# A change to a kernel

A Trainium2 kernel in Tile for eight cores. Each change is traced through the code before it is run; then its result is given, and at the end why.

## The inputs

From the reference program:

~~~python
kernel_name = 'mk_xattn_ffn_d1_seqx_r4_634a4f'
~~~

The reference program's inputs, by name, type and shape, before any split over the cores:

~~~text
x: bfloat16 [8, 256, 512]
ctx_2048: bfloat16 [8, 256, 512]
L0_xattn_time_decay: bfloat16 [512]
L0_xattn_time_first: bfloat16 [512]
L0_ffn_gate_weight: bfloat16 [64, 512]
L0_ffn_Wg: bfloat16 [64, 352, 512]
L0_ffn_Wu: bfloat16 [64, 352, 512]
L0_ffn_Wd: bfloat16 [64, 512, 352]
L0_ffn_Sg: bfloat16 [704, 512]
L0_ffn_Su: bfloat16 [704, 512]
L0_ffn_Sd: bfloat16 [512, 704]
~~~

## The kernel

This version passes the check below.

~~~python
import numpy as np
from concourse import mybir
import concourse.bass as bass
from concourse.kernels.custom_comms.mesh import tile_mesh_einops_device
from concourse.libnrt import PhysicalAddress
from concourse.replica_groups import get_dma_mask_from_physical, logical_to_physical_core_id
bf = mybir.dt.bfloat16
f32 = mybir.dt.float32
i32 = mybir.dt.int32
u32 = mybir.dt.uint32
A = mybir.AluOpType
AF = mybir.ActivationFunctionType
AX = mybir.AxisListType
E8 = ("core_a", "core_b", "hbm")
RG = [list(range(8))]
NEG = -1e38
NT = 2048
DUM = 192
WKV_ORDER = (
        "kk1G kk2V kk0G P2V s2V P0V kk3G f2r2A s0G P3V dm2V P1V dr2A f22A f1r0V dm0V f1r2A d22A de2A s3G s1V B2V f2r0A n2a2G "
        "d20A dr0A dm3V f20A de0A dm1V ev2G f12A As2V dr1A d23A ev0G As0V de1A d21A f10A B0V f1r1A n2a0G den2G dn22V ev1V ev3G "
        "ln2A f11A ex2A dr3A f2r1A t10V t12G n2b2G de3A den0V f21A B1V *19 dn20G f1r3A ln0A n2c2G As1V den1V x12V f13A n2b0G ex0A "
        "f2r3A n2a1G B3V dn21V As3V den3V t11G f23A n2c0G ln1A n2b1V x10V t13V ex1A n2c1V x1b2A dn23G n2a3G x1l2V x11G x1b0A "
        "x1b1G mm2P *1 x1l1G n2b3V x1l0V mm0P *1 ln3A ex3A n2c3V x13V mm1P *1 x1b3V x1l3V mm3P "
)
def input_shard_spec():
    return {
        "x": (E8, None, None),
        "ctx_2048": (E8, None, None),
        "L0_ffn_Wg": (E8, None, None),
        "L0_ffn_Wu": (E8, None, None),
        "L0_ffn_Wd": (E8, None, None),
    }
def _const_table():
    r = np.arange(128)
    R, e, h = r // 16, (r // 2) % 8, r % 2
    j = 2 * R + h
    mprev = ((e[:, None] == e[None, :]) & (j[:, None] < j[None, :])).astype(np.float32)
    esel = (e[:, None] == np.arange(8)[None, :]).astype(np.float32)
    cols = np.stack([e * 4096.0, np.where(j == 15, (e + 1) * 4096.0, 0.0), h * 8.0 + R], 1)
    q = np.arange(16)
    p = (q[None, :] % 2) * 96 + r[:, None]
    m191 = (p == 191).astype(np.float32)
    sdum = np.where(m191 > 0, NT + DUM - 1, 0)
    return np.concatenate([mprev, esel, cols, p, m191, sdum, 1 - m191], 1).astype(np.float32)
def kernel(tc, ins, outs):
    nc = tc.nc
    x, ctx = ins["x"], ins["ctx_2048"]
    Wg, Wu, Wd = ins["L0_ffn_Wg"], ins["L0_ffn_Wu"], ins["L0_ffn_Wd"]
    Sg, Su, Sd = ins["L0_ffn_Sg"], ins["L0_ffn_Su"], ins["L0_ffn_Sd"]
    gate, td, tf = ins["L0_ffn_gate_weight"], ins["L0_xattn_time_decay"], ins["L0_xattn_time_first"]
    out = outs[0]
    V, S, G, PE = nc.vector, nc.scalar, nc.gpsimd, nc.tensor
    with (
        tc.tile_pool(name="c", bufs=1) as cp,
        tc.tile_pool(name="w", bufs=1) as wp,
        tc.tile_pool(name="dram", bufs=1, space=bass.MemoryType.DRAM) as dp,
        tc.tile_pool(name="ps", bufs=1, space=bass.MemoryType.PSUM) as pp,
        tc.tile_pool(name="r", bufs=2) as rp,
    ):
        kpc = tc.tile_pool(name="k", bufs=1)
        kp = kpc.__enter__()
        def ps(tag, bufs, shape, dt=f32):
            return pp.tile(shape, dt, tag=tag, bufs=bufs, name=f"ps{tag}")
        def after(later, earlier):
            tc.add_manual_dep(later if isinstance(later, mybir.Instruction) else later.ins, earlier.ins.name,
                              mybir.DependencyInfo(mybir.DependencyClass.NoSync, mybir.DependencyReason.DATA), reason="queue order")
        def exchange(out_ap, in_ap, stream, behind=None, trail=None, sizes=None, **pattern):
            with tc.collective(replica_groups=RG, shared_outs=[out_ap], sems=1, stream=stream) as cc:
                if behind is not None:
                    after(cc.barrier_signals[0], behind)
                inc = cc.remote_dma_broadcast_einops(out_ap, in_ap, remote_sem=cc.sems[0], sizes=sizes, **pattern)
                if trail is not None:
                    after(cc.triggers[-1], trail)
                cc.wait_inc(cc.sems[0], inc, acquire=[out_ap])
            return cc.triggers[-1]
        class Line:
            def __init__(self):
                self.last = None
            def __call__(self, i):
                if self.last is not None:
                    after(i, self.last)
                self.last = i
                return i
        class Queue:
            gate = last = None
            def group(self):
                self.gate = self.last
            def _put(self, i):
                if self.gate is not None:
                    after(i, self.gate)
                self.last = i
                return i
            def matmul(self, *a, **k):
                return self._put(nc.tensor.matmul(*a, **k))
            def transpose(self, *a, **k):
                return self._put(nc.tensor.transpose(*a, **k))
        PQ = Queue()
        PA = lambda shape, dt=f32: ps("A", 3, shape, dt)
        PT = lambda shape, dt=f32: ps("T", 1, shape, dt)
        PL = lambda shape, dt=f32: ps("L", 2, shape, dt)
        PO = lambda shape, dt=f32: ps("O", 2, shape, dt)
        S.preload_act_table_set("natural_log_exp_and_others")
        xT = cp.tile([128, 4, 256], bf, name="xT")
        vT = cp.tile([128, 4, 256], bf, name="vT")
        gTb = cp.tile([128, 4, 64], bf, name="gTb")
        nc.sync.dma_start_transpose(out=xT[:], in_=x[0, :, :])
        nc.sync.dma_start_transpose(out=vT[:], in_=ctx[0, :, :])
        nc.sync.dma_start_transpose(out=gTb[:], in_=gate[:, :])
        wu8 = cp.tile([8, 128], bf, name="wu8")
        S.dma_start(out=wu8[0:4, :], in_=td.rearrange("(k p) -> k p", p=128))
        S.dma_start(out=wu8[4:8, :], in_=tf.rearrange("(k p) -> k p", p=128))
        tab = nc.inline_tensor(_const_table(), name="xconst")
        NCOL = 128 + 8 + 3 + 64
        ct = cp.tile([128, NCOL], f32, name="ct")
        S.dma_start(out=ct[:], in_=tab[:, :])
        esel, ecol = ct[:, 128:136], ct[:, 136:139]
        pcon, m191, sdum, n191 = (ct[0:96, 139 + 16 * i:155 + 16 * i] for i in range(4))
        ones = cp.tile([128, 128], bf, name="ones")
        V.memset(ones[:], 1.0)
        onem = cp.tile([128, 128], bf, name="onem")
        V.memset(onem[:], 1.0 / 512)
        ident = cp.tile([128, 128], bf, name="ident")
        G.affine_select(out=ident[:], in_=ones[:], compare_op=A.is_equal, fill=0.0, base=0, pattern=[[-1, 128]], channel_multiplier=1)
        triu = cp.tile([128, 128], bf, name="triu")
        G.affine_select(out=triu[:], in_=ones[:], compare_op=A.is_ge, fill=0.0, base=0, pattern=[[1, 128]], channel_multiplier=-1)
        rho = cp.tile([128, 8, 192], f32, name="rho")
        G.iota(rho[:], pattern=[[4096, 8], [1, 192]], base=0, channel_multiplier=0, allow_small_or_imprecise_dtypes=True)
        mprev = cp.tile([128, 128], bf, name="mprev")
        G.tensor_copy(out=mprev[:], in_=ct[:, 0:128])
        eselb = cp.tile([128, 8], bf, name="eselb")
        G.tensor_copy(out=eselb[:], in_=esel)
        epsT = cp.tile([128, 1], f32, name="epsT")
        V.memset(epsT[:], 1e-5)
        yp = dp.tile([NT + DUM, 512], bf, name="yp")
        old = dp.tile([8, 512], bf, name="old")
        hd = dp.tile([NT + DUM, 512], bf, name="hd")
        sgT = wp.tile([128, 4, 704], bf, name="sgT")
        suT = wp.tile([128, 4, 704], bf, name="suT")
        sdT = wp.tile([128, 6, 512], bf, name="sdT")
        nc.sync.dma_start_transpose(out=sgT[:], in_=Sg[:, :])
        nc.sync.dma_start_transpose(out=suT[:], in_=Su[:, :])
        nc.sync.dma_start_transpose(out=sdT[:, 0:5, :], in_=Sd[:, 0:640])
        nc.sync.dma_start_transpose(out=sdT[:, 5:6, :], in_=Sd[:, 576:704])
        wgT = [wp.tile([128, 4, 2, 352], bf, name=f"wg{e}") for e in range(4)]
        wuT = [wp.tile([128, 4, 2, 352], bf, name=f"wu{e}") for e in range(4)]
        wdT = [wp.tile([128, 3, 2, 512], bf, name=f"wd{e}") for e in range(4)]
        load_q = Line()
        def load(send, behind=None):
            i = load_q(send())
            if behind is not None:
                tc.add_manual_dep(i.ins, behind.ins.name, mybir.DependencyInfo(mybir.DependencyClass.Sync, mybir.DependencyReason.DATA), reason="order of the DMA queue")
        def pair(i, parts=1):
            sends = []
            for w, W in ((wgT[i], Wg), (wuT[i], Wu)):
                n = 2 // parts
                for e in range(0, 2, n):
                    sends.append((w[:, :, e:e + n, :], W[2 * i + e:2 * i + e + n].rearrange("e m c -> (e m) c")))
            es = slice(2 * i, 2 * i + 2)
            wd = Wd[es].rearrange("e c m -> (e c) m")
            sends += [(wdT[i][:, 0:2], wd[:, 0:256]), (wdT[i][:, 2:3], wd[:, 224:352])]
            return [(lambda dst=dst, src=src: nc.sync.dma_start_transpose(out=dst.rearrange("p k e m -> p k (e m)"), in_=src)) for dst, src in sends]
        zt = cp.tile([128, 1024], bf, name="zt")
        V.memset(zt[:], 0.0)
        dummy = lambda d: lambda: nc.sync.dma_start(out=d[NT:NT + DUM, :].rearrange("(p k) c -> p (k c)", p=96), in_=zt[0:96, :])
        zero = lambda i: lambda: nc.sync.dma_start(out=yp[i * 256:(i + 1) * 256, :].rearrange("(p k) c -> p (k c)", p=128), in_=zt[:])
        for send in pair(0) + [dummy(hd)] + pair(1)[0:1]:
            load(send)
        vq, sq_, gq, pq = Line(), Line(), Line(), Line()
        kk = kp.tile([128, 4, 256], f32, name="kk")
        xc = kp.tile([128, 4, 256], f32, name="xc")
        sq = kp.tile([128, 4, 256], bf, name="sq")
        rs = kp.tile([128, 256], f32, name="rs")
        mp = PA([128, 256])
        for k in range(4):
            pq(PE.matmul(mp[:], lhsT=onem[:], rhs=xT[:, k, :], start=(k == 0), stop=(k == 3)))
        wups = PL([128, 8], bf)
        pq(PE.transpose(wups[:], wu8[:], ident[0:8, 0:8]))
        wu = cp.tile([128, 8], f32, name="wu")
        nw = cp.tile([128, 4], f32, name="nw")
        nu = cp.tile([128, 4], f32, name="nu")
        gmp = PL([128, 64])
        for k in range(4):
            pq(PE.matmul(gmp[:], lhsT=onem[:], rhs=gTb[:, k, :], start=(k == 0), stop=(k == 3)))
        vp = PA([128, 256])
        for k in range(4):
            vq(V.tensor_tensor(out=xc[:, k, :], in0=xT[:, k, :], in1=mp[:], op=A.subtract))
            sq_(S.activation(out=sq[:, k, :], in_=xc[:, k, :], func=AF.Square))
            pq(PE.matmul(vp[:], lhsT=onem[:], rhs=sq[:, k, :], start=(k == 0), stop=(k == 3)))
        gc = kp.tile([128, 4, 64], f32, name="gc")
        vq(V.tensor_tensor(out=gc[:], in0=gTb[:], in1=gmp[:].unsqueeze(1).to_broadcast([128, 4, 64]), op=A.subtract))
        ghi = cp.tile([128, 4, 64], bf, name="ghi")
        gq(G.tensor_copy(out=ghi[:], in_=gc[:]))
        glo = cp.tile([128, 4, 64], bf, name="glo")
        gq(G.tensor_tensor(out=glo[:], in0=gc[:], in1=ghi[:], op=A.subtract))
        sq_(S.activation(out=wu[:, 4:8], in_=wups[:, 4:8], func=AF.Copy))
        sq_(S.activation(out=nw[:], in_=wups[:, 0:4], func=AF.Exp))
        sq_(S.activation(out=nu[:], in_=wups[:, 4:8], func=AF.Copy, scale=-1.0))
        sq_(S.activation(out=wu[:, 0:4], in_=nw[:], func=AF.Copy, scale=-1.0))
        sq_(S.activation(out=rs[:], in_=vp[:], func=AF.Ln, bias=epsT[:]))
        sq_(S.activation(out=rs[:], in_=rs[:], func=AF.Exp, scale=-0.5))
        Pp = kp.tile([128, 4, 257], f32, name="Pp")
        Ap = kp.tile([128, 4, 257], f32, name="Ap")
        Bp = kp.tile([128, 4, 257], f32, name="Bp")
        G.memset(Pp[:, :, 0:1], NEG)
        G.memset(Ap[:, :, 0:1], 0.0)
        G.memset(Bp[:, :, 0:1], 0.0)
        x1 = kp.tile([128, 4, 256], f32, name="x1")
        x1b = cp.tile([128, 4, 256], bf, name="x1b")
        x1l = kp.tile([128, 4, 256], bf, name="x1l")
        lgp = PA([128, 2, 64])
        mp2 = PA([128, 256])
        names = ("dec", "d2", "e1", "e2", "ev")
        tmps = [{nm: kp.tile([128, 256], f32, name=f"w{nm}{c}")[:] for nm in names} for c in range(4)]
        for c in range(4):
            tmps[c]["s"] = tmps[c]["n2"] = kk[:, c, :]
            tmps[c]["den"] = xc[:, c, :]
        chunks_done = []
        def stage(op, c, eng):
            t = tmps[c]
            nw_c, u_c, nu_c, w_c = nw[:, c:c + 1], wu[:, 4 + c:5 + c], nu[:, c:c + 1], wu[:, c:c + 1]
            P0, A0, B0 = Pp[:, c, 0:256], Ap[:, c, 0:256], Bp[:, c, 0:256]
            vc = vT[:, c, :]
            E = {"V": V, "A": S, "G": G, "P": PE}[eng]
            def relu(out, bias, flip, flip_bias):
                if eng == "A":
                    return S.activation(out=out, in_=t["s"], func=AF.Relu, bias=flip_bias if flip else bias, scale=-1.0 if flip else 1.0)
                return V.tensor_scalar(out=out, in0=t["s"], scalar1=bias, scalar2=0.0, op0=A.add, op1=A.min if flip else A.max)
            def tt(out, a, b, o):
                return E.tensor_tensor(out=out, in0=a, in1=b, op=o)
            def ex(out, a, scale):
                return S.activation(out=out, in_=a, func=AF.Exp, scale=scale)
            if op == "kk":
                return tt(kk[:, c, :], xc[:, c, :], rs[:], A.mult)
            if op == "P":
                return V.tensor_tensor_scan(out=Pp[:, c, 1:257], data0=w_c.to_broadcast([128, 256]), data1=kk[:, c, :], initial=NEG, op0=A.add, op1=A.max)
            if op == "s":
                return tt(t["s"], kk[:, c, :], P0, A.subtract)
            if op == "dr":
                return relu(t["dec"], nw_c, False, None)
            if op == "de":
                return ex(t["dec"], t["dec"], -1.0)
            if op == "dm":
                return E.tensor_scalar(out=t["d2"], in0=t["s"], scalar1=nw_c, scalar2=0.0, op0=A.add, op1=A.min)
            if op == "d2":
                return ex(t["d2"], t["d2"], 1.0)
            if op == "f1r":
                return relu(t["e1"], u_c, False, None)
            if op == "f1":
                return ex(t["e1"], t["e1"], -1.0)
            if op == "f2r":
                t["flip"] = eng == "A"
                return relu(t["e2"], u_c, True, nu_c)
            if op == "f2":
                return ex(t["e2"], t["e2"], -1.0 if t["flip"] else 1.0)
            if op == "B":
                return V.tensor_tensor_scan(out=Bp[:, c, 1:257], data0=t["dec"], data1=t["d2"], initial=0.0, op0=A.mult, op1=A.add)
            if op == "ev":
                return tt(t["ev"], t["d2"], vc, A.mult)
            if op == "As":
                return V.tensor_tensor_scan(out=Ap[:, c, 1:257], data0=t["dec"], data1=t["ev"], initial=0.0, op0=A.mult, op1=A.add)
            if op == "den":
                return tt(t["den"], t["e1"], B0, A.mult)
            if op == "dn2":
                return tt(t["den"], t["den"], t["e2"], A.add)
            if op == "ln":
                return S.activation(out=t["den"], in_=t["den"], func=AF.Ln)
            if op == "ex":
                return ex(t["den"], t["den"], -1.0)
            if op == "n2a":
                return tt(t["n2"], t["e2"], vc, A.mult)
            if op == "t1":
                return tt(t["ev"], t["e1"], A0, A.mult)
            if op == "n2b":
                return tt(t["n2"], t["n2"], t["ev"], A.add)
            if op == "n2c":
                return tt(t["n2"], t["n2"], t["den"], A.mult)
            if op == "x1":
                return tt(x1[:, c, :], t["n2"], xT[:, c, :], A.add)
            if op == "x1b":
                return S.activation(out=x1b[:, c, :], in_=x1[:, c, :], func=AF.Copy) if eng == "A" else E.tensor_copy(out=x1b[:, c, :], in_=x1[:, c, :])
            if op == "x1l":
                return tt(x1l[:, c, :], x1[:, c, :], x1b[:, c, :], A.subtract)
            first, last = not chunks_done, len(chunks_done) == 3
            chunks_done.append(c)
            pq(PE.matmul(mp2[:], lhsT=onem[:], rhs=x1b[:, c, :], start=first, stop=last))
            for a, b in ((x1b, ghi), (x1b, glo), (x1l, ghi)):
                for tt_ in range(2):
                    i = pq(PE.matmul(lgp[:, tt_, :], lhsT=a[:, c, tt_ * 128:(tt_ + 1) * 128], rhs=b[:, c, :],
                                     start=(first and b is ghi and a is x1b and tt_ == 0), stop=(last and a is x1l and tt_ == 1)))
            return i
        lines = {"V": vq, "A": sq_, "G": gq, "P": pq}
        warm_ps = PL([64, 256])
        def warm(n):
            for _ in range(n):
                i = pq(PE.matmul(warm_ps[:], lhsT=ident[:, 0:64], rhs=zt[:, 0:256], start=True, stop=True))
                yield i
        for word in WKV_ORDER.split():
            if word[0] == "*":
                behind = vq.last.ins.name
                for i in warm(int(word[1:])):
                    tc.add_manual_dep(i.ins, behind, mybir.DependencyInfo(mybir.DependencyClass.Sync, mybir.DependencyReason.DATA), reason="in time with the scan")
                continue
            lines[word[-1]](stage(word[:-2], int(word[-2]), word[-1]))
        wkv_pool = gq.last
        xb2 = cp.tile([128, 4, 256], bf, name="xb2")
        vtp = PL([128, 2])
        tps = [PO([128, 512], bf), PT([128, 512], bf)]
        for k in range(4):
            vq(V.tensor_tensor(out=xb2[:, k, :], in0=x1[:, k, :], in1=mp2[:], op=A.subtract))
            sq_(S.activation(out=sq[:, k, :], in_=xb2[:, k, :], func=AF.Square))
        for what, k in (("turn", 0), ("turn", 1), ("var", 0), ("turn", 2), ("var", 1), ("turn", 3), ("var", 2), ("var", 3)):
            for t in range(2):
                if what == "turn":
                    pq(PE.transpose(tps[t][:, k * 128:(k + 1) * 128], xb2[:, k, t * 128:(t + 1) * 128], ident[:]))
                else:
                    pq(PE.matmul(vtp[:, t:t + 1], lhsT=sq[:, k, t * 128:(t + 1) * 128], rhs=onem[:, 0:1], start=(k == 0 and t == 0), stop=(k == 3 and t == 1)))
            if what == "turn" and k < 2:
                for _ in warm(1):
                    pass
        rst = cp.tile([128, 2], f32, name="rst")
        sq_(S.activation(out=rst[:], in_=vtp[:], func=AF.Ln, bias=epsT[:]))
        sq_(S.activation(out=rst[:], in_=rst[:], func=AF.Exp, scale=-0.5))
        PQ.last = pq.last
        shs = {}
        def shared_mm(which, t, half, pool):
            PQ.group()
            ps_ = pool([128, 352])
            for k in range(4):
                PQ.matmul(ps_[:], lhsT=xb2[:, k, t * 128:(t + 1) * 128], rhs=(sgT, suT)[which][:, k, half * 352:(half + 1) * 352], start=(k == 0), stop=(k == 3))
            shs[which, t, half] = ps_
        shared_mm(0, 0, 0, PA)
        shared_mm(1, 0, 0, PA)
        gm = kp.tile([128, 2, 8], f32, name="gm")
        vq(V.tensor_reduce(out=gm[:].rearrange("p t g -> p (t g)"), in_=lgp[:].rearrange("p t (g e) -> p (t g) e", e=8), axis=AX.X, op=A.max))
        g8 = kp.tile([128, 2, 8], f32, name="g8")
        for t in range(2):
            vq(V.max(out=g8[:, t, :], in_=gm[:, t, :]))
        pen = kp.tile([128, 2, 8], f32, name="pen")
        vq(V.tensor_tensor(out=pen[:], in0=gm[:], in1=g8[:, :, 2:3].to_broadcast([128, 2, 8]), op=A.is_ge))
        vq(V.tensor_scalar(out=pen[:], in0=pen[:], scalar1=-1.0, scalar2=1e30, op0=A.add, op1=A.mult))
        ml = kp.tile([128, 2, 64], f32, name="ml")
        vq(V.tensor_tensor(out=ml[:].rearrange("p t (g e) -> p (t g) e", e=8), in0=lgp[:].rearrange("p t (g e) -> p (t g) e", e=8),
                           in1=pen[:].rearrange("p t g -> p (t g)").unsqueeze(2).to_broadcast([128, 16, 8]), op=A.add))
        nb = kp.tile([128, 2], f32, name="nb")
        vq(V.scalar_tensor_tensor(out=nb[:], in0=g8[:, :, 0], scalar=-1.0, in1=rst[:], op0=A.mult, op1=A.mult))
        m8 = kp.tile([128, 2, 8], f32, name="m8")
        for t in range(2):
            vq(V.max(out=m8[:, t, :], in_=ml[:, t, :]))
        sel = kp.tile([128, 2, 64], bf, name="sel")
        vq(V.tensor_tensor(out=sel[:], in0=ml[:], in1=m8[:, :, 5:6].to_broadcast([128, 2, 64]), op=A.is_ge))
        ex = kp.tile([128, 2, 64], f32, name="ex")
        den_s = kp.tile([128, 2], f32, name="den_s")
        for t in range(2):
            sq_(S.activation(out=ex[:, t, :], in_=lgp[:, t, :], func=AF.Exp, scale=rst[:, t:t + 1], bias=nb[:, t:t + 1], accum_out=den_s[:, t:t + 1]))
        htok = cp.tile([128, 2, 512], bf, name="htok")
        for t in range(2):
            vq(V.tensor_scalar(out=htok[:, t, :], in0=tps[t][:], scalar1=rst[:, t:t + 1], scalar2=None, op0=A.mult))
        vq(V.reciprocal(out=den_s[:], in_=den_s[:]))
        wsel = kp.tile([128, 2, 64], bf, name="wsel")
        for t in range(2):
            vq(V.scalar_tensor_tensor(out=wsel[:, t, :], in0=ex[:, t, :], scalar=den_s[:, t:t + 1], in1=sel[:, t, :], op0=A.mult, op1=A.mult))
        LW = cp.tile([64, 2, 256], bf, name="LW")
        lwp = [PO([64, 256]), warm_ps]
        PQ.group()
        for t in range(2):
            PQ.matmul(lwp[t][:, 0:128], lhsT=sel[:, t, :], rhs=triu[:], start=True, stop=True)
        shared_mm(0, 0, 1, PA)
        PQ.group()
        for t in range(2):
            PQ.matmul(lwp[t][:, 128:256], lhsT=wsel[:, t, :], rhs=ident[:], start=True, stop=True)
        shared_mm(1, 0, 1, PL)
        for t in range(2):
            vq(V.tensor_copy(out=LW[:, t, :], in_=lwp[t][:]))
        last_exp = sq_.last
        X = cp.tile([128, 260], bf, name="X")
        hdv = hd[0:NT, :].rearrange("(k R p) f -> k R p f", R=8, k=2)
        sent = exchange(hdv[0], htok[:, 0, :], "h", behind=wkv_pool, repeat="R p f -> S R p f")
        sent = exchange(X[:, 0:256], LW[:], "w", behind=wkv_pool, trail=sent, rearrange="R (S e) h f -> S (R e h) f")
        sent = exchange(hdv[1], htok[:, 1, :], "g", behind=wkv_pool, trail=sent, repeat="R p f -> S R p f")
        kpc.__exit__(None, None, None)
        lpc = tc.tile_pool(name="late", bufs=1, reuse_waits="tile")
        lt = lpc.__enter__()
        sact = cp.tile([128, 6, 256], bf, name="sact")
        base = cp.tile([128, 2, 512], f32, name="base")
        ats = [rp.tile([128, 704], bf, name="at") for _ in range(2)]
        def shared_gate(t, half):
            sg = rp.tile([128, 352], bf, name="sg")
            after(S.activation(out=sg[:], in_=shs[0, t, half][:], func=AF.Silu, scale=rst[:, t:t + 1]), last_exp)
            V.scalar_tensor_tensor(out=ats[t][:, half * 352:(half + 1) * 352], in0=shs[1, t, half][:], scalar=rst[:, t:t + 1], in1=sg[:], op0=A.mult, op1=A.mult)
        def shared_turn(t):
            PQ.group()
            ps_ = PT([128, 6, 128], bf)
            for c in range(6):
                m0 = c * 128 if c < 5 else 576
                PQ.transpose(ps_[:, c, :], ats[t][:, m0:m0 + 128], ident[:])
            S.activation(out=sact[:, :, t * 128:(t + 1) * 128], in_=ps_[:], func=AF.Copy)
        outs_ps = {}
        def shared_out(t, cs=range(6)):
            PQ.group()
            if 0 in cs:
                outs_ps[t] = PO([128, 512])
            o = outs_ps[t]
            tok = slice(t * 128, (t + 1) * 128)
            for c in cs:
                lo = 64 if c == 5 else 0
                PQ.matmul(o[:], lhsT=sact[lo:128, c, tok], rhs=sdT[lo:128, c, :], start=(c == 0), stop=False)
            if 5 in cs:
                for k in range(4):
                    PQ.matmul(o[:, k * 128:(k + 1) * 128], lhsT=x1b[:, k, tok], rhs=ident[:], start=False, stop=(k == 3))
                S.activation(out=base[:, t, :], in_=o[:], func=AF.Copy)
        shared_gate(0, 0)
        shared_gate(0, 1)
        shared_mm(0, 1, 0, PA)
        shared_mm(1, 1, 0, PA)
        shared_gate(1, 0)
        shared_turn(0)
        cnt = cp.tile([128, 1], f32, name="cnt")
        V.tensor_copy(out=cnt[:], in_=X[:, 127:128])
        cps = PL([128, 16])
        PQ.group()
        PQ.matmul(cps[:, 0:1], lhsT=mprev[:], rhs=X[:, 127:128], start=True, stop=True)
        PQ.matmul(cps[:, 8:16], lhsT=X[:, 127:128].to_broadcast([128, 128]), rhs=eselb[:], start=True, stop=True)
        shared_mm(0, 1, 1, PA)
        shared_mm(1, 1, 1, PA)
        shared_gate(1, 1)
        ab = cp.tile([128, 2], f32, name="ab")
        V.tensor_tensor(out=ab[:, 0:1], in0=cps[:, 0:1], in1=ecol[:, 0:1], op=A.add)
        V.tensor_scalar(out=ab[:, 1:2], in0=ab[:, 0:1], scalar1=cnt[:], scalar2=ecol[:, 1:2], op0=A.add, op1=A.max)
        nem = cp.tile([128, 8], f32, name="nem")
        V.tensor_scalar(out=nem[:], in0=cps[:, 8:16], scalar1=-1.0, scalar2=191.0, op0=A.add, op1=A.max)
        V.scalar_tensor_tensor(out=rho[:, :, 191], in0=nem[:], scalar=-191.0, in1=rho[:, :, 191], op0=A.add, op1=A.add)
        V.tensor_scalar(out=X[:, 256:257], in0=cps[:, 0:1], scalar1=-1.0, scalar2=None, op0=A.mult)
        V.scalar_tensor_tensor(out=X[:, 257:258], in0=cps[:, 0:1], scalar=-1.0, in1=X[:, 256:257], op0=A.mult, op1=A.subtract)
        G.tensor_copy(out=X[:, 258:259], in_=ecol[:, 2:3])
        oh = cp.tile([128, 8, 192], bf, name="oh")
        tokf = cp.tile([96, 16], f32, name="tokf")
        wsl = cp.tile([96, 16], f32, name="wsl")
        pl = cp.tile([96, 16], f32, name="pl")
        idg = cp.tile([96, 16], i32, name="idg")
        ids = cp.tile([96, 16], i32, name="ids")
        tmp = cp.tile([96, 16], f32, name="tmp")
        chain, m01s = [], []
        def finish(steps):
            for _ in steps:
                pass
        def lists(e0, e1, PS=PL):
            es, gs, n = slice(e0, e1), slice(2 * e0, 2 * e1), e1 - e0
            qs = range(2 * e0, 2 * e1)
            ga = rp.tile([128, 2, 192], bf, name="ga")
            first = V.tensor_scalar(out=ga[:, 0:n, :], in0=rho[:, es, :], scalar1=ab[:, 0:1], scalar2=None, op0=A.is_ge)
            if chain:
                after(first, chain[-1])
            chain.append(first)
            hot = V.scalar_tensor_tensor(out=oh[:, es, :], in0=rho[:, es, :], scalar=ab[:, 1:2], in1=ga[:, 0:n, :], op0=A.is_lt, op1=A.mult)
            chain.append(hot)
            if m01s:
                after(hot, m01s[-1])
            yield
            lhs = lambda q: oh[:, q // 2, (q % 2) * 96:(q % 2) * 96 + 96]
            sp = PS([96, 4, 4])
            PQ.group()
            for i, q in enumerate(qs):
                PQ.matmul(sp[:, i, 0:3], lhsT=lhs(q), rhs=X[:, 256:259], start=True, stop=True)
            found = V.scalar_tensor_tensor(out=pl[:, gs], in0=sp[:, 0:2 * n, 0], scalar=1.0, in1=pst[:, gs], op0=A.add, op1=A.add)
            after(found, chain[-1])
            V.tensor_tensor(out=pl[:, gs], in0=pl[:, gs], in1=sp[:, 0:2 * n, 1], op=A.add)
            V.tensor_scalar(out=tokf[:, gs], in0=sp[:, 0:2 * n, 2], scalar1=128.0, scalar2=None, op0=A.mult)
            lps = []
            for q0 in range(2 * e0, 2 * e1, 2):
                if q0 > 2 * e0:
                    yield
                    PQ.group()
                lp = PL([96, 2, 256])
                lw = rp.tile([96, 2, 128], f32, name="lw")
                for i in range(2):
                    PQ.matmul(lp[:, i, :], lhsT=lhs(q0 + i), rhs=X[:, 0:256], start=True, stop=True)
                for i in range(2):
                    qc = slice(q0 + i, q0 + i + 1)
                    j1 = rp.tile([96, 128], bf, name="j1")
                    V.tensor_scalar(out=j1[:], in0=lp[:, i, 0:128], scalar1=pl[:, qc], scalar2=0.0, op0=A.is_lt, op1=A.add, accum_out=tmp[:, qc])
                S.activation(out=lw[:], in_=lp[:, :, 128:256], func=AF.Copy)
                lps.append((q0, lp, lw))
            V.tensor_tensor(out=tokf[:, gs], in0=tokf[:, gs], in1=tmp[:, gs], op=A.add)
            V.scalar_tensor_tensor(out=tmp[:, gs], in0=tokf[:, gs], scalar=float(NT), in1=pcon[:, gs], op0=A.is_ge, op1=A.mult)
            found = V.tensor_tensor(out=idg[:, gs], in0=tokf[:, gs], in1=tmp[:, gs], op=A.add)
            chain.append(found)
            after(V.tensor_tensor(out=tokf[:, gs], in0=tokf[:, gs], in1=tmp[:, gs], op=A.add), found)
            for q0, lp, lw in lps:
                yield
                found = chain[-1]
                for i in range(2):
                    qc = slice(q0 + i, q0 + i + 1)
                    j2 = rp.tile([96, 128], bf, name="j2")
                    weigh = V.scalar_tensor_tensor(out=j2[:], in0=lp[:, i, 0:128], scalar=pl[:, qc], in1=lw[:, i, :], op0=A.is_equal, op1=A.mult, accum_out=wsl[:, qc])
                    after(weigh, found)
                chain.append(weigh)
            V.tensor_tensor(out=wsl[:, gs], in0=wsl[:, gs], in1=m191[:, gs], op=A.max)
            V.tensor_tensor(out=tmp[:, gs], in0=tokf[:, gs], in1=n191[:, gs], op=A.mult)
            V.tensor_tensor(out=ids[:, gs], in0=tmp[:, gs], in1=sdum[:, gs], op=A.add)
            yield
        l0, l1 = lists(0, 1, PO), lists(1, 2, PO)
        next(l0)
        pst = cp.tile([96, 16], f32, name="pst")
        V.tensor_tensor(out=pst[:].rearrange("p (e h) -> p e h", h=2), in0=m191.rearrange("p (e h) -> p e h", h=2),
                        in1=nem[0:96, :].unsqueeze(2).to_broadcast([96, 8, 2]), op=A.mult)
        pst_op = V.tensor_tensor(out=pst[:], in0=pst[:], in1=pcon, op=A.max)
        thr = cp.tile([128, 1], f32, name="thr")
        thr_op = V.tensor_scalar(out=thr[:], in0=cps[:, 0:1], scalar1=-1.0, scalar2=192.0, op0=A.mult, op1=A.add)
        after(pst_op, chain[-1])
        after(thr_op, chain[-1])
        next(l0)
        shared_out(0, range(0, 3))
        next(l1)
        next(l1)
        shared_turn(1)
        shared_out(0, range(3, 6))
        shared_out(1, range(0, 3))
        gts, bts = {}, {}
        def gather(e, behind=None):
            gts[e] = []
            for q in (2 * e, 2 * e + 1):
                gt = rp.tile([96, 512], bf, name="gt", bufs=8)
                got = G.indirect_dma_start(out=gt[:], out_offset=None, in_=hd[:, :],
                                           in_offset=bass.IndirectOffsetOnAxis(ap=idg[:, q:q + 1].bitcast(u32), axis=0))
                if behind is not None:
                    after(got, behind)
                gts[e].append(gt)
            return got
        def turn(e, behind=None, halves=(0, 1)):
            PQ.group()
            cs = slice(halves[0] * 96, halves[-1] * 96 + 96)
            bt_ps = PT([128, 4, 192], bf)
            for hh in halves:
                for k in range(4):
                    PQ.transpose(bt_ps[:, k, hh * 96:(hh + 1) * 96], gts[e][hh][:, k * 128:(k + 1) * 128], ident[0:96, 0:96])
            if e not in bts:
                bts[e] = rp.tile([128, 4, 192], bf, name="bt")
            if 1 <= e <= 4 or e == 0 and halves == (0,):
                S.activation(out=bts[e][:, :, cs], in_=bt_ps[:, :, cs], func=AF.Copy)
                return
            copy = V.tensor_copy(out=bts[e][:, :, cs], in_=bt_ps[:, :, cs])
            if behind is not None:
                after(copy, behind)
            chain.append(copy)
        def up(e, halves=(0, 1), between=None):
            wg, wu_ = (w[e // 2][:, :, e % 2, :] for w in (wgT, wuT))
            bt, n = bts[e], 96 * len(halves)
            cs = slice(halves[0] * 96, halves[0] * 96 + n)
            act, sgl = (rp.tile([128, 3, 192], bf, name=name)[:, :, 0:n] for name in ("act", "sgl"))
            PQ.group()
            g01, u01, gu2 = PA([128, 2, n]), PA([128, 2, n]), PA([128, 2, n])
            for dst, wt in ((g01, wg), (u01, wu_)):
                for c in range(2):
                    for k in range(4):
                        PQ.matmul(dst[:, c, :], lhsT=wt[:, k, c * 128:(c + 1) * 128], rhs=bt[:, k, cs], start=(k == 0), stop=(k == 3))
            S.activation(out=sgl[:, 0:2, :], in_=g01[:], func=AF.Silu)
            m01s.append(V.tensor_tensor(out=act[:, 0:2, :], in0=u01[:], in1=sgl[:, 0:2, :], op=A.mult))
            if between is not None:
                between()
                PQ.group()
            for i, wt in enumerate((wg, wu_)):
                for k in range(4):
                    PQ.matmul(gu2[:, i, :], lhsT=wt[:, k, 224:352], rhs=bt[:, k, cs], start=(k == 0), stop=(k == 3))
            S.activation(out=sgl[:, 2, :], in_=gu2[:, 0, :], func=AF.Silu)
            gated = V.tensor_tensor(out=act[:, 2, :], in0=gu2[:, 1, :], in1=sgl[:, 2, :], op=A.mult)
            for hh in halves:
                acts[e, hh] = (act, (hh - halves[0]) * 96)
            return gated
        def down(e, hh):
            wd = wdT[e // 2][:, :, e % 2, :]
            q = 2 * e + hh
            act, h0 = acts.pop((e, hh))
            hs = slice(h0, h0 + 96)
            ot = rp.tile([96, 512], bf, name="ot", bufs=6)
            ca = 512 if e < 6 else 288
            for cs, pool in ((slice(0, ca), PO), (slice(ca, 512), PL)):
                if cs.start == 512:
                    continue
                o = pool([96, 512])
                PQ.group()
                PQ.matmul(o[:, cs], lhsT=act[:, 0, hs], rhs=wd[:, 0, cs], start=True, stop=False)
                PQ.matmul(o[:, cs], lhsT=act[0:96, 1, hs], rhs=wd[0:96, 1, cs], start=False, stop=False)
                PQ.matmul(o[:, cs], lhsT=act[:, 2, hs], rhs=wd[:, 2, cs], start=False, stop=True)
                if cs.start == 0:
                    S.activation(out=ot[:, cs], in_=o[:, cs], func=AF.Copy, scale=wsl[:, q:q + 1])
                else:
                    V.tensor_scalar(out=ot[:, cs], in0=o[:, cs], scalar1=wsl[:, q:q + 1], scalar2=None, op0=A.mult)
                yield
            if hh == 1:
                nc.sync.dma_start(out=old[e:e + 1, :], in_=ot[95:96, :])
            sc = G.indirect_dma_start(out=yp[:, :], out_offset=bass.IndirectOffsetOnAxis(ap=ids[:, q:q + 1].bitcast(u32), axis=0),
                                      in_=ot[:], in_offset=None, compute_op=A.add)
            if hh == 1:
                tc.declare_no_dep(sc.ins, scs[2 * e].ins, reason="the two halves of one expert's slots hold distinct rows")
            for p in (scs[2 * e - 2:2 * e] if e else ()):
                tc.add_manual_dep(sc.ins, p.ins.name, mybir.DependencyInfo(mybir.DependencyClass.Sync, mybir.DependencyReason.DATA),
                                  reason="the experts' rows add up one expert after the other")
            scs.append(sc)
            PQ.group()
        acts, scs = {}, []
        every = [lt.tile([128, 7, 256], bf, name=f"every{i}") for i in range(4)]
        mark = cp.tile([1, 4], f32, name="mark")
        late_loads = {0: [zero(i) for i in range(4)], 1: [zero(i) for i in range(4, 8)] + [dummy(yp)], 3: pair(1, 2)[2:] + pair(2, 2) + pair(3, 2)}
        marked = [None]
        def fetch(e):
            got = gather(e, marked[0])
            marked[0] = G.memset(mark[:, e:e + 1], 0.0)
            after(marked[0], got)
            for send in late_loads.get(e, ()):
                load(send, marked[0])
        fetch(0)
        fetch(1)
        turn(0, halves=(0,))
        shared_out(1, range(3, 6))
        turn(0, chain[-1], halves=(1,))
        l23 = lists(2, 4, PT)
        for e in range(6):
            if e == 0:
                up(0, (0,))
                next(l23)
                gated = up(0, (1,))
                finish(l0)
                next(l23)
            else:
                if e in (1, 3):
                    ls = lists(e + 3, e + 5)
                    next(ls)
                gated = up(e)
                chain.append(gated)
                if e == 1:
                    finish(l23)
                if e in (2, 4):
                    finish(ls)
            turn(e + 1, gated)
            if e in (1, 3):
                next(ls)
            if 1 < e:
                gather(e + 2, scs[-1])
            finish(down(e, 0))
            if e == 0:
                finish(l1)
                next(l23)
                fetch(2)
                fetch(3)
            finish(down(e, 1))
            if e in (1, 3):
                next(ls)
        late = scs[-1]
        for e in (6, 7):
            gated = up(e, (0,))
            if e == 6:
                turn(7, gated)
            early = down(e, 0)
            up(e, (1,), between=lambda: next(early))
            finish(early)
            finish(down(e, 1))
        th = cp.tile([64, 2], f32, name="th")
        exchange(th[:], thr[:], "w", behind=late, sizes={"h": 2, "e": 8}, rearrange="G (S e h) f -> S (G e) (h f)")
        ovf = cp.tile([64, 2, 128], bf, name="ovf")
        for t in range(2):
            V.scalar_tensor_tensor(out=ovf[:, t, :], in0=LW[:, t, 0:128], scalar=th[:, t:t + 1], in1=LW[:, t, 128:256], op0=A.is_ge, op1=A.mult)
        ypv = yp[0:NT, :].rearrange("(k S p) (h c) -> k h S p c", S=8, k=2, h=2)
        ov = out.rearrange("r (k p) (h c) -> k h p r c", p=128, h=2)
        ol = cp.tile([64, 512], bf, name="ol")
        ys = [lt.tile([128, 8, 256], bf, name=f"ys{i}") for i in range(4)]
        idle_ps = PA([128, 512])
        PQ.group()
        for _ in range(22):
            PQ.matmul(idle_ps[:], lhsT=ident[:], rhs=zt[:, 0:512], start=True, stop=True)
        PQ.group()
        fin = [cp.tile([128, 256], bf, name=f"fin{i}") for i in range(4)]
        with tc.collective(replica_groups=RG, shared_outs=[ol[:]] + [t[:] for t in ys + every], sems=10, stream="y") as cc:
            after(cc.barrier_signals[0], late)
            part, done, home, sent = cc.sems[0:4], cc.sems[4], cc.sems[5:9], cc.sems[9]
            def send(i):
                return cc.remote_dma_broadcast_einops(ys[i][:], ypv[i // 2, i % 2], remote_sem=part[i], local_sem=done, rearrange="R S p c -> S p R c")
            inc_ol = cc.remote_dma_broadcast_einops(ol[:], old[:, :], remote_sem=part[0], local_sem=done, repeat="R e c -> S (R e) c")
            incs = [send(i) for i in range(3)]
            for i in range(4):
                if i == 1:
                    incs.append(send(3))
                if i == 0:
                    cc.wait_inc(part[0], inc_ol + incs[0], acquire=[ol[:], ys[0][:]])
                else:
                    cc.wait_inc(part[i], incs[i], acquire=[ys[i][:]])
                t, h = i // 2, i % 2
                cs = slice(h * 256, (h + 1) * 256)
                o = PO([128, 256])
                for r in range(8):
                    PQ.matmul(o[:], lhsT=ident[:], rhs=ys[i][:, r, :], start=(r == 0), stop=False)
                PQ.matmul(o[:], lhsT=ovf[:, t, :], rhs=ol[:, cs], start=False, stop=True)
                V.tensor_tensor(out=fin[i][:], in0=o[:], in1=base[:, t, cs], op=A.add)
                for arm in tc.SwitchCoreId([mybir.EngineType.Pool]):
                    me = arm.logical % 8
                    phys = lambda r: logical_to_physical_core_id(arm.logical - me + r, arm.node_id_4)
                    root = phys(0)
                    pa = PhysicalAddress.from_phys(root, node_id=arm.node_id_4)
                    if me:
                        mask = get_dma_mask_from_physical(arm.pa.phys, root)
                        cc.remote_dma(every[i][:, me - 1, :], fin[i][:], remote_sem=home[i], local_sem=sent, pid=pa.pnc, routing_id=pa.rid,
                                      dma_engine_mask=mask)
                        if i == 3:
                            cc.wait_inc(sent, 4 * bin(mask).count("1"), acquire_for_writing=[f[:] for f in fin], block_collective=True)
                    else:
                        n = sum(bin(get_dma_mask_from_physical(phys(r), root)).count("1") for r in range(1, 8))
                        cc.wait_inc(home[i], n, acquire=[every[i][:]])
            cc.wait_inc(done, 5 * nc.gpsimd.remote_dma_broadcast_local_sem_inc, acquire_for_writing=[old[:, :], yp[0:NT, :]], block_collective=True)
        with tc.If(nc.sync.partition_id() == 0):
            own = lambda i: nc.sync.dma_start(out=ov[i // 2, i % 2][:, 0, :], in_=fin[i][:])
            rest = lambda i: nc.sync.dma_start(out=ov[i // 2, i % 2][:, 1:8, :], in_=every[i][:])
            for store, i in ((own, 0), (own, 1), (rest, 0), (own, 2), (rest, 1), (own, 3), (rest, 2), (rest, 3)):
                store(i)
        lpc.__exit__(None, None, None)
~~~

## The check

Each version is built for the chip and then run in the instruction-level simulator with its race detector on. The run must end, and the outputs must be finite and agree with the reference within bounds. A version can fail by a data race, a semaphore race, a deadlock, NaN or inf, wrong values, a read of memory that it has not written, or a refusal by the build. The simulator fills memory that was never written with NaN and refuses most reads of bytes that still belong to an earlier tile. Tile gives a tile its slot at its first write; tiles of one tag take their slots in the order in which the code first writes them, while other ready work may be reordered; a deadlock over slots is found when the kernel is built.

## Change 1, to the kernel above

~~~diff
--- before.py
+++ after.py
@@ -384,10 +384,13 @@
         sact = cp.tile([128, 6, 256], bf, name="sact")
         base = cp.tile([128, 2, 512], f32, name="base")
         ats = [rp.tile([128, 704], bf, name="at") for _ in range(2)]
-        def shared_gate(t, half):
+        def shared_gate(t, half, behind=None):
             sg = rp.tile([128, 352], bf, name="sg")
             after(S.activation(out=sg[:], in_=shs[0, t, half][:], func=AF.Silu, scale=rst[:, t:t + 1]), last_exp)
-            V.scalar_tensor_tensor(out=ats[t][:, half * 352:(half + 1) * 352], in0=shs[1, t, half][:], scalar=rst[:, t:t + 1], in1=sg[:], op0=A.mult, op1=A.mult)
+            gated = V.scalar_tensor_tensor(out=ats[t][:, half * 352:(half + 1) * 352], in0=shs[1, t, half][:], scalar=rst[:, t:t + 1], in1=sg[:], op0=A.mult, op1=A.mult)
+            if behind is not None:
+                after(gated, behind)
+            return gated
         def shared_turn(t):
             PQ.group()
             ps_ = PT([128, 6, 128], bf)
@@ -416,14 +419,15 @@
         shared_gate(1, 0)
         shared_turn(0)
         cnt = cp.tile([128, 1], f32, name="cnt")
-        V.tensor_copy(out=cnt[:], in_=X[:, 127:128])
+        counted = V.tensor_copy(out=cnt[:], in_=X[:, 127:128])
+        for i in range(3):
+            load(zero(i), counted)
         cps = PL([128, 16])
         PQ.group()
         PQ.matmul(cps[:, 0:1], lhsT=mprev[:], rhs=X[:, 127:128], start=True, stop=True)
         PQ.matmul(cps[:, 8:16], lhsT=X[:, 127:128].to_broadcast([128, 128]), rhs=eselb[:], start=True, stop=True)
         shared_mm(0, 1, 1, PA)
         shared_mm(1, 1, 1, PA)
-        shared_gate(1, 1)
         ab = cp.tile([128, 2], f32, name="ab")
         V.tensor_tensor(out=ab[:, 0:1], in0=cps[:, 0:1], in1=ecol[:, 0:1], op=A.add)
         V.tensor_scalar(out=ab[:, 1:2], in0=ab[:, 0:1], scalar1=cnt[:], scalar2=ecol[:, 1:2], op0=A.add, op1=A.max)
@@ -505,17 +509,26 @@
         V.tensor_tensor(out=pst[:].rearrange("p (e h) -> p e h", h=2), in0=m191.rearrange("p (e h) -> p e h", h=2),
                         in1=nem[0:96, :].unsqueeze(2).to_broadcast([96, 8, 2]), op=A.mult)
         pst_op = V.tensor_tensor(out=pst[:], in0=pst[:], in1=pcon, op=A.max)
+        after(pst_op, chain[-1])
         thr = cp.tile([128, 1], f32, name="thr")
         thr_op = V.tensor_scalar(out=thr[:], in0=cps[:, 0:1], scalar1=-1.0, scalar2=192.0, op0=A.mult, op1=A.add)
-        after(pst_op, chain[-1])
         after(thr_op, chain[-1])
+        next(l1)
         next(l0)
         shared_out(0, range(0, 3))
         next(l1)
-        next(l1)
+        chain.append(shared_gate(1, 1, chain[-1]))
         shared_turn(1)
         shared_out(0, range(3, 6))
+        l23 = lists(2, 4, PT)
+        next(l23)
+        finish(l0)
         shared_out(1, range(0, 3))
+        next(l23)
+        finish(l1)
+        next(l23)
+        shared_out(1, range(3, 6))
+        finish(l23)
         gts, bts = {}, {}
         def gather(e, behind=None):
             gts[e] = []
@@ -536,7 +549,7 @@
                     PQ.transpose(bt_ps[:, k, hh * 96:(hh + 1) * 96], gts[e][hh][:, k * 128:(k + 1) * 128], ident[0:96, 0:96])
             if e not in bts:
                 bts[e] = rp.tile([128, 4, 192], bf, name="bt")
-            if 1 <= e <= 4 or e == 0 and halves == (0,):
+            if 1 <= e <= 4 or e == 0:
                 S.activation(out=bts[e][:, :, cs], in_=bt_ps[:, :, cs], func=AF.Copy)
                 return
             copy = V.tensor_copy(out=bts[e][:, :, cs], in_=bt_ps[:, :, cs])
@@ -601,7 +614,7 @@
         acts, scs = {}, []
         every = [lt.tile([128, 7, 256], bf, name=f"every{i}") for i in range(4)]
         mark = cp.tile([1, 4], f32, name="mark")
-        late_loads = {0: [zero(i) for i in range(4)], 1: [zero(i) for i in range(4, 8)] + [dummy(yp)], 3: pair(1, 2)[2:] + pair(2, 2) + pair(3, 2)}
+        late_loads = {1: [zero(i) for i in range(3, 8)] + [dummy(yp)], 3: pair(1, 2)[2:] + pair(2, 2) + pair(3, 2)}
         marked = [None]
         def fetch(e):
             got = gather(e, marked[0])
@@ -609,27 +622,19 @@
             after(marked[0], got)
             for send in late_loads.get(e, ()):
                 load(send, marked[0])
-        fetch(0)
-        fetch(1)
+        for e in range(4):
+            fetch(e)
         turn(0, halves=(0,))
-        shared_out(1, range(3, 6))
-        turn(0, chain[-1], halves=(1,))
-        l23 = lists(2, 4, PT)
         for e in range(6):
             if e == 0:
-                up(0, (0,))
-                next(l23)
+                up(0, (0,), between=lambda: turn(0, halves=(1,)))
                 gated = up(0, (1,))
-                finish(l0)
-                next(l23)
             else:
                 if e in (1, 3):
                     ls = lists(e + 3, e + 5)
                     next(ls)
                 gated = up(e)
                 chain.append(gated)
-                if e == 1:
-                    finish(l23)
                 if e in (2, 4):
                     finish(ls)
             turn(e + 1, gated)
@@ -638,11 +643,6 @@
             if 1 < e:
                 gather(e + 2, scs[-1])
             finish(down(e, 0))
-            if e == 0:
-                finish(l1)
-                next(l23)
-                fetch(2)
-                fetch(3)
             finish(down(e, 1))
             if e in (1, 3):
                 next(ls)
~~~

### Trace

1. Hunks in order.
 - `shared_gate` takes `behind` and returns its Vector op. It touches tag `sg`, the PSUM tiles in `shs` and `ats`.
 - `counted` names the `cnt` copy. Three `load(zero(i), counted)` calls follow it, writing `yp` rows 0..767 from the SP queue. The early `shared_gate(1, 1)` call goes.
 - `after(pst_op, ...)` moves up. `next(l1)` comes before `next(l0)`. `shared_gate(1, 1, chain[-1])` is placed before `shared_turn(1)`. `l23` is built and run to its end here, between the `shared_out` parts. Tags PO, PL, PT, `ga`, `lw`.
 - `turn(0, halves=(1,))` now copies on Scalar.
 - `late_loads` loses entry 0, and entry 1 now starts at zero(3).
 - `fetch` runs for e = 0..3 up front (tags `gt` and `mark`). `turn(0, halves=(1,))` moves inside `up(0, (0,))`. The old list and fetch calls in the loop go.

2. Names. `load` does `behind.ins.name`, and `counted` is the object returned by a Vector op, the same kind as `chain` entries passed to `after`. `pst` is assigned before the second `next(l0)`, and the generators read it only past their first yield. `m01s` is empty when `l23` starts, so `if m01s:` skips. `chain` is nonempty at every `chain[-1]`.

3. Does moving `shared_gate(1, 1)` leave `ats[1]` unwritten at a read? Columns 352..703 are written by it, and their only reader is `shared_turn(1)`, which the code calls on the next line. It reads `shs[0,1,1]` and `shs[1,1,1]`, the last two PA tiles before `up(0)`. PA has three slots. `shared_mm(1,1,1)` is the fourth of t=1's tiles, and it can use a slot freed by `shared_gate(1, 0)`, which stands earlier. No PA tile is first written between there and `up`, so the longer hold blocks nothing.

4. Can the Vector chain turn back on itself? The edges run: l0 first, l0 hot, then pst_op and thr_op behind it. Next come l1 first and l1 hot, l0 found, l0 idg, l1 found, l1 idg, gated(1,1), l23 first, l23 hot, l0 weigh, and l23 found. l1 weigh sits behind l0 weigh. Each op's data is ready no later than that: gated needs Silu output and PA sums, and neither waits for list results. l23 found needs its `sp`, made from `oh[:, 2:4]` by l23 hot. All edges point forward.

5. PL slots (2). The live order is `warm_ps`, `vtp`, `shs[1,0,1]`, `cps`, lp(l0), lp(l1), lp(l23,q=4), lp(l23,q=6). While `cps` is live, lp(l0) needs the earlier tiles gone: `warm_ps` after the LW copy, and `shs[1,0,1]` after `shared_gate(0,1)`. lp(l1) needs `cps` gone, whose last reader is thr_op, behind l0 hot only. lp(q=4) needs lp(l0)'s weigh: `finish(l0)` comes before the second `next(l23)`. lp(q=6) needs lp(l1)'s weigh: `finish(l1)` comes before the third. Neither weigh waits on the later lp. The slots close without a cycle.

6. PO slots (2): sp(l0), outs_ps[0], sp(l1), outs_ps[1], then `down`. sp(l1) waits for Vector reads of sp(l0), which need `pst` and l1 hot, both earlier. outs_ps[1] is first written after `finish(l0)`, with sp(l1)'s reads already traced, so a slot opens. `down(0, 0)` needs outs_ps[0] or [1] copied to `base`; both are complete by `shared_out(1, range(3, 6))`. PE interleaves other matmuls into the open outs_ps[1] group. The Trainium skill says `first_mm` clears only its own bank, so the l23 matmuls in PT and PL leave that partial sum alone.

7. PT (1): shared_turn(0), shared_turn(1), sp(l23), turn(0,a), turn(0,b), turn(1). Each one's reader (Scalar copy, or the three Vector reads of `sp`) is traced before the next writer. sp(l23) is [96,4,4] f32, one bank. The group rule `self.gate = self.last` keeps PE in this order and needs nothing later.

8. `lw` and `ga` have two slots each. The third `lw` (l23,q=4) waits on l0 weigh; the fourth waits on l1 weigh; both are earlier. The third `ga` waits on l0 hot. `j1` and `j2` have no readers.

9. Is `yp` fully zeroed before the accumulate scatter? Early calls cover i = 0, 1, 2; entry 1 covers `range(3, 8)` and the dummy rows. 3 + 5 = 8 blocks of 256 = 2048 rows, plus 192. `zt` is memset long before. The scatter names `yp[:, :]`, so every zero block overlaps it and Tile orders the write. Could the early zeros stall SP in a ring? They wait on `counted`, hence on the `"w"` exchange, which waits on nothing later in SP's `load_q` line. The next SP loads wait for `fetch` marks, which depend on lists only.

10. `fetch` for e = 0..3: each makes two `gt` tiles, 8 in all, exactly `bufs=8`. The ninth, in `gather(4)` at e=2, needs `gts[0]` free, and both halves of turn(0) precede it. idg columns: fetch(2) and fetch(3) read 4..7, written by the third `next(l23)`, complete before. On Pool the four fetches are chained through `mark` columns 0..3 of a [1,4] tile. No fetch waits on a scatter, so fetch(3)'s transposes become ready without the expert loop. Weight loads: `pair(1)[0:1]` took the whole Wg of pair 1, and `[2:]` of the two-part list drops just its two Wg parts.

11. `up(0, (0,), between=turn)`: `bts[0]` exists from the first half. The Scalar copy writes columns 96:192 from bt_ps columns 96:192, the ones transposed. The later gu2 matmuls read columns 0:96, so no bytes are mixed. `up(0, (1,))` reads 96:192 after that copy. PA: g01, u01, gu2 are first written in code order and turn uses no PA. `act` has two slots, both held until the downs, and up(1) follows both downs. The PSUM source and bf16 SBUF output of the Scalar copy match the first half's legal form.

12. wsl columns 0..7 and ids 0..7 are written by the finishes of l0, l1 and l23, before any `down`. At e=1, `next(ls)` chains behind l23's last weigh and m01 of `up(0,(1,))`; its `sp` and first `lp` take PL slots that the finished lists have freed. At e=2, `finish(ls)` is unchanged, and e=3..5 are as printed before.

13. The riskiest new access is the third PL use by l23 while l0 and l1 are unfinished; `finish(l0)` and `finish(l1)`, set before the second and third `next(l23)`, close it. The early zeros close on the overlap with `yp[:, :]`. No fault stands, and the forecast is that the version passes.

Verdict before the run: it passes the check (chance of passing: 88 in 100).

### Result

The version passed the check.

## Why change 1 passed

A near version deadlocked:

~~~text
concourse.bass_interp.DeadlockException: Deadlock detected!
Tile psL_607 (needed by I-609, InstMatmult from kernel.py::95) is waiting for a slot of tag 'L' of pool 'ps' (bufs=2); all of that tag's slots are held by psL_540, psL_584.
If the tiles on a line above must be live at the same time, raise bufs= for their tag or give some of them another tag.
Core 0, ins I-610, InstMatmult from kernel.py::95 deadlocked waiting for instruction I-609, InstMatmult from kernel.py::95 to start in instruction I-610
Core 0, ins I-612, InstTensorScalarPtr from kernel.py::485 deadlocked waiting for instruction I-610, InstMatmult from kernel.py::95 to complete in instruction I-612
[cut]
~~~

From that version to this one:

~~~diff
--- before.py
+++ after.py
@@ -511,4 +511,7 @@
         pst_op = V.tensor_tensor(out=pst[:], in0=pst[:], in1=pcon, op=A.max)
         after(pst_op, chain[-1])
+        thr = cp.tile([128, 1], f32, name="thr")
+        thr_op = V.tensor_scalar(out=thr[:], in0=cps[:, 0:1], scalar1=-1.0, scalar2=192.0, op0=A.mult, op1=A.add)
+        after(thr_op, chain[-1])
         next(l1)
         next(l0)
@@ -516,7 +519,4 @@
         next(l1)
         chain.append(shared_gate(1, 1, chain[-1]))
-        thr = cp.tile([128, 1], f32, name="thr")
-        thr_op = V.tensor_scalar(out=thr[:], in0=cps[:, 0:1], scalar1=-1.0, scalar2=192.0, op0=A.mult, op1=A.add)
-        after(thr_op, chain[-1])
         shared_turn(1)
         shared_out(0, range(3, 6))
~~~

The tight place is tag `L`, `bufs=2`, when `lists(1, 2, PO)` first writes its `lp`. `cps` and the `lp` of `l0` can then hold both slots. The `l0` tile stays until its weigh ops in `finish(l0)`, which the chain puts behind the `idg` op of `l1` and so behind the `lp` of `l1`, so `cps` must go first, and its last reader is `thr_op`.

Here `after(thr_op, chain[-1])` is traced when `chain[-1]` is the `hot` op of `l0`. `thr_op` therefore needs nothing from `l1`, and `cps` is released.

The near version traced the same three `thr` lines after `chain.append(shared_gate(1, 1, chain[-1]))`. There `chain[-1]` was the gate op, itself behind the `idg` op of `l1`, which needs the `accum_out=tmp[:, qc]` op reading the `lp` of `l1`. So that `lp` waited for `cps`, `cps` for `thr_op`, and `thr_op` for that `lp`.

The message says psL_607 waits while psL_540 and psL_584 hold the tag; likely these are the `lp` of `l1`, `cps` and the `lp` of `l0`. I-612, waiting on I-610, is likely the `tmp` op. The rule comes from the message and the code: a slot frees only after its tile's last access, and a queue-order edge can place that access behind the tile that wants the slot. The original kernel also traced `thr_op` behind `l0`'s `hot`.

On a chip. No chip run of this version is shown, and a pass in the simulator leaves that open.

The trace in hindsight. Step 5 decided it: `cps` goes with thr_op, "behind `l0` hot only", and that is the edge the near version lost.

Step 1 is false in saying that `l23` is run to its end "between the `shared_out` parts": `finish(l23)` follows the last part, `shared_out(1, range(3, 6))`.

Step 9 is false in "which depend on lists only": each `gather` also reads `hd[:, :]`, filled by the `"h"` and `"g"` exchanges and `dummy(hd)`.

Step 13 is false in "third PL use by l23": `l23` writes `PL` twice, q0 = 4 and q0 = 6, since its `sp` is in `PT`. That step also ranks those uses above the `lp` of `l1` that the near version shows breaking.

No step rested on left-out lines. The pass settles the slot orders of tags `L`, `O`, `T` and `A` for this build.

To carry over. When list work is reordered around a two-slot PSUM tag, find the last reader of each tile holding a slot and follow its manual order edges. At least one of those tiles must have no path that leads back to the tile waiting for that slot.
